# Audio tower: gated convolution, masked attention and three gated experts, four batches

A Trainium2 kernel in raw Bass, and a series of changes to it. Each change is traced through the code, then its result is given.

The kernel pipelines three stages over the batch: "M" (gated convolution, normalisation, first attention scores), "A" (the rest of attention) and "F" (three gated experts). `passes` unrolls a prologue (where `p.first` holds, called the first pass in the traces) and a `FIRST` pass, loops over `MID`, and drains with a last pass and an epilogue; each engine walks the same ordered list of step keys. The tensor engine fills a ring of three PSUM tensors and raises `filled`; the scalar or vector engine empties them and raises `emptied`. Weights arrive by DMAs counted on `w_in` and `w_all`, while constants are built at start-up by the Pool engine (`made`, `consts`) and the vector engine (`zeroed`). Every order between engines comes from an explicit semaphore wait, with most counts worked out by `Tally`.

## The inputs

The reference program's inputs, by name, type and shape:

~~~text
x: float32 [4, 750, 192]
L0_tok_W_in: float32 [384, 192]
L0_tok_conv_w: float32 [384, 1, 4]
L0_tok_conv_b: float32 [384]
L0_tok_W_x: float32 [384, 384]
L0_tok_W_z: float32 [384, 384]
L0_tok_W_out: float32 [192, 384]
L0_tok_gamma: float32 [192]
L0_tok_beta: float32 [192]
L0_attn_w_attn: float32 [576, 192]
L0_attn_b_attn: float32 [576]
L0_attn_w_proj: float32 [192, 192]
L0_attn_b_proj: float32 [192]
L0_ffn_Wqk: float32 [192, 384]
L0_ffn_bqk: float32 [384]
L0_ffn_Wv: float32 [3, 192, 64]
L0_ffn_bv: float32 [3, 64]
L0_ffn_conv_w: float32 [64, 1, 3]
L0_ffn_conv_b: float32 [64]
L0_ffn_glob: float32 [4, 64]
L0_ffn_pos_bias: float32 [64, 64]
L0_ffn_Wg1: float32 [192, 32]
L0_ffn_bg1: float32 [32]
L0_ffn_Wg2: float32 [32, 3]
L0_ffn_bg2: float32 [3]
L0_ffn_Wp: float32 [192, 192]
L0_ffn_bp: float32 [192]
~~~

## The kernel

This version passes the check below. Parts that the changes do not touch are left out, as marked.

~~~python
from contextlib import ExitStack
import concourse.bass as bass
from concourse import mybir
F32 = mybir.dt.float32
F32R = mybir.dt.float32r
BF16 = mybir.dt.bfloat16
ACT = mybir.ActivationFunctionType
ALU = mybir.AluOpType
AX = mybir.AxisListType
B, T, D = 4, 750, 192
DI = 2 * D
TAPS = 4
P, NT = 125, 6
KH, NK = 96, 2
MI = DI // 128
H, DH = 12, 16
HG, NG = 4, 3
E, HD, GH = 3, 64, 32
VS = 32
SPLIT = 500
C0 = 512 - SPLIT
RING = 3
NEG = -1.0e30
QPARTS = (0, 0, 0, 1, 1, 2)
KPARTS = (0, 1, 2, 0, 1, 0)
STACK = DH * len(QPARTS)
QRUNS = ((0, 3, 0, True), (3, 2, 1, True), (5, 1, 2, True))
KRUNS = ((0, 3, 0, False), (3, 2, 0, False), (5, 1, 0, False))
QK_ORDER = (0, NK, 1, NK + 1)
HT = H // NK
MPARTS = 2
LAG, END_LAG, TURN_LAG = 0, 1, 1
F_LEAD = 2
HOLD = 3
AHEAD = 5
M_HOLD = 2
TURN = 3
def cuts(a, z):
    return [(s, e) for s, e in ((a, min(z, SPLIT)), (max(a, SPLIT), z)) if s < e]
HEADS = {"s1": tuple(1024 // max(256, 1 << (P * (i + 1) - 1).bit_length()) for i in range(NT)),
         "s2": tuple(1024 // max(256, 1 << (P * (NT - i) - 1).bit_length()) for i in range(NT))}
def steps(st, kind, g):
    if st == "F":
        return [(st, kind, g, i, 0) for i in range(NT)]
    return [(st, kind, g, i, h) for i in range(NT) for h in range(0, HG, HEADS[kind][i])]
def heads_in_tiles(g):
    out = []
    for h in range(HG * g, HG * (g + 1)):
        if out and h // HT == out[-1][0]:
            out[-1][2] += 1
        else:
            out.append([h // HT, h % HT, 1, h - HG * g])
    return out
A_STEPS = len(steps("A", "s1", 0))
# ... lines 55 to 84 left out
GROUPS = [("A", 0), ("A", 1), ("F", 0), ("F", 1), ("F", 2), ("A", 2)]
SLOT = (0, 1, 1)
A1_AT, F_AT, A2_AT = A_STEPS, 2 * A_STEPS, 2 * A_STEPS + E * NT
EARLIEST = {("A", 1): lambda k: HOLD + k * (A_STEPS - HOLD - AHEAD) // A_STEPS,
# ... lines 89 to 123 left out
F_FROM, F_TO = 2, 38
M_FROM = 2
LD_AHEAD = 8
O_FROM = 6
# ... lines 128 to 154 left out
def checked(order):
    at = {k: n for n, k in enumerate(order)}
    assert at["A", "pv", NG - 1, NT - 1] < at["M", "v", 0]
    assert max(at[steps("A", "s2", 0)[-1]], at["M", "pw", 1]) < at["M", "ld", 0] < at["M", "s1", 0, 0, 0]
    assert at["A", "mt", NG - 1] < at["M", "s1", 0, 0, 0] and at["A", "s1", 2, 0, 0] > at["A", "ld", 2]
    if order is MID:
        assert max(at["F", "lo", 0, 2], at["F", "vg", NT // 2 - 1]) < at["M", "xt", 0]
        assert at["F", "g3"] < at["F", "yt", 0] and at["F", "lo", 0, 2] < at["F", "s1", 0, 0, 0]
    for st in "MAF":
        assert [k for k in order if k[0] == st] in ([], [k for k in MID if k[0] == st])
MID = order_of("MAF", F_TO)
PROLOGUE = [k for k in MID if k[0] == "M"]
FIRST = order_of("MA", M_FROM)
LAST = [k for k in MID if k[0] != "M"]
EPILOGUE = [k for k in MID if k[0] == "F"]
checked(MID)
checked(FIRST)
EMPTIER = {("M", n): "dve" for n in ("s1", "mt")}
# ... lines 173 to 178 left out
def in_ring(k):
    return k[:2] in EMPTIER
UNITS = {st: [k for k in MID if k[0] == st and in_ring(k)] for st in "MAF"}
FILL_AT = {k: n + 1 for ks in UNITS.values() for n, k in enumerate(ks)}
EMPTY_AT, EMPTY_PER = {}, {}
# ... lines 184 to 188 left out
SPLIT_AT = {n: c + 1 for c, n in enumerate(k[2] for k in MID if k[:2] == ("F", "hi"))}
class Tally:
    def __init__(self, sem, per, start=0):
        self.sem, self.per, self.start = sem, per, start
    def at(self, b, k):
        i, off = b
        return self.sem, i * self.per + (off * self.per + self.start + k)
class Pass:
    def __init__(self, order, i):
        self.order = order
        self.first = order is PROLOGUE
        self.b = {"M": (i, 2), "A": (i, 1), "F": (i, 0)}
        self.stages = {k[0] for k in order}
        self.groups = [g for g in GROUPS if g[0] in self.stages]
        self.products = [k for k in order if k[1] == "pv"]
        units = [k for k in order if in_ring(k)]
        self.slot = {k: n % RING for n, k in enumerate(units)}
        self.old = {k: units[n - RING] for n, k in enumerate(units) if n >= RING}
O_IN = 0
O_QK = O_IN + DI
O_V = O_QK + 2 * D
O_PROJ = O_V + D
O_FQK = O_PROJ + D
O_VG = O_FQK + 2 * D
O_WP = O_VG + D + GH
W96 = O_WP + D
O_X = 0
O_Z = O_X + DI
O_OUT = O_Z + DI
W128 = O_OUT + D
C_CONV = 0
C_QK = C_CONV + MI * (TAPS + 1)
C_FQK = C_QK + 2 * NK
C_FC = C_FQK + E
COLS = C_FC + 4
R_GAMMA = 0
R_BETA = R_GAMMA + D
R_BV = R_BETA + D
R_BPROJ = R_BV + D
R_BV2 = R_BPROJ + D
R_BG1 = R_BV2 + D
R_BP = R_BG1 + GH
R_WG2 = R_BP + D
R_BG2 = R_WG2 + E * GH
ROWS = R_BG2 + E
N_CONSTS = 4
CONSTS = (-0.5, 0.5, -1.0, D / (D - 1.0), 1e-6, 1e-5)
NSTAT = 2 * NT + 1
def audio_tower(nc, x, w96, w128, cols, rows, out):
    with ExitStack() as ctx:
        def sb(name, shape, dt=F32):
            return ctx.enter_context(nc.sbuf_tensor(name, shape, dt))
        def sem(name):
            return ctx.enter_context(nc.semaphore(name))
        def tally(name, per, start=0):
            return Tally(sem(name), per, start)
        W = sb("W", [KH, NK, W96])
        W3 = sb("W3", [128, MI, W128])
        Cc = sb("Cc", [128, COLS])
        R = sb("R", [P, ROWS])
        idf = sb("idf", [128, 128])
        idb = sb("idb", [128, 128], BF16)
        mask_q = sb("mask_q", [P, P + 1], BF16)
        mask_k = sb("mask_k", [P, P + 1], BF16)
        expo = sb("expo", [P, len(CONSTS), NT])
        xin = sb("xin", [P, NT, D])
        stats = sb("stats", [P, 3, NT, 6])
# ... lines 256 to 262 left out
        h1 = sb("h1", [P, NT, D])
        qs = sb("qs", [STACK + MPARTS, 2, HG, T], BF16)
        ks = sb("ks", [STACK + MPARTS, 2, HG, T], BF16)
        va_ = sb("vaug", [P, NT, H, VS])
        m3 = sb("m3", [P, 2, KH])
        mb = sb("mb", [P, HG * NT], BF16)
# ... lines 269 to 288 left out
        def over(tensors):
            with ExitStack() as stage:
                return [stage.enter_context(nc.sbuf_tensor(n, s, dt)) for n, s, dt in tensors]
# ... lines 292 to 302 left out
        stackd = nc.dram_tensor("stackd", [B, 2 * NK, len(QPARTS), KH, T], BF16, kind="Internal").ap()
        rowsd = nc.dram_tensor("rowsd", [NG, MPARTS * HG * NT, P], BF16, kind="Internal").ap()
        rowsf = nc.dram_tensor("rowsf", [E, 2 * NT, P], F32, kind="Internal").ap()
        ps = [ctx.enter_context(nc.psum_tensor(f"ps{n}", [128, 1024], F32)) for n in range(RING)]
        acc = ctx.enter_context(nc.psum_tensor("acc", [128, 1024], F32))
# ... lines 308 to 350 left out
        def ring(p, key):
            return ps[p.slot[key]]
        def filled_at(p, key):
            return filled[key[0]].at(p.b[key[0]], FILL_AT[key])
        def emptied_at(p, key):
            return emptied[key[0], EMPTIER[key[:2]]].at(p.b[key[0]], EMPTY_AT[key])
        def free_at(p, key):
            return emptied_at(p, p.old[key])
        def one(ap, b):
            i, off = b
            return ap[i + off:i + off + 1] if isinstance(i, int) else ap[off:][bass.ds(i, 1)]
        def passes(eng, run):
            run(Pass(PROLOGUE, -2), None)
            run(Pass(FIRST, -1), Pass(PROLOGUE, -2))
            with eng.Fori(0, B - 2) as i:
                run(Pass(MID, i), Pass(MID, i - 1))
            run(Pass(LAST, B - 2), Pass(MID, B - 3))
            run(Pass(EPILOGUE, B - 1), Pass(LAST, B - 2))
        M_END = ("M", "v", NT // 2 - 1)
        A_END = ("A", "p", NT // 2 - 1)
        F_END = ("F", "p2", NT // 2 - 1)
        @block.sync
        def _(sp):
            sp.dma_start(W[:, :, 0:DI], w96[:, :, 0:DI]).then_inc(w_in, 16)
            sp.dma_start(Cc[:, :], cols).then_inc(w_in, 16)
            def run(p, before):
                for key in p.order:
                    st, what = key[:2]
                    b = p.b[st]
                    if key == ("M", "x"):
                        if before:
                            sp.wait_ge(*filled_at(before, ("M", "xt", NK - 1)))
                        if "F" in p.stages:
                            sp.wait_ge(*stored.at(p.b["F"], 0))
                        sp.dma_start(xin[:, :, :], one(x, b).rearrange("o (n p) d -> p (o n) d", p=P)
                                     ).then_inc(x_in.sem, 16)
                    elif what == "pw":
                        n = key[2]
                        tile = QK_ORDER[n]
                        sp.wait_ge(*split.at(b, 4 * (n + 1)))
                        for r, count, part, spread in QRUNS if tile < NK else KRUNS:
                            src = parts[:, n % 2, part:part + 1, :].to_broadcast([KH, count, T]) if spread \
                                else parts[:, n % 2, part:part + count, :]
                            sp.dma_start(one(stackd, b)[:, tile, r:r + count].rearrange("o r p t -> p (o r) t"), src
                                         ).then_inc(stack_w[n].sem, 16)
                    elif what == "ld":
                        g = key[2]
                        if "A" in p.stages:
                            sp.wait_ge(*filled_at(p, steps("A", "s2", {"M0": 0, "A2": 1, "M1": NG - 1}[f"{st}{g}"])[-1]))
                        if st == "M":
                            for n in ((0, 1), (2, 3))[g]:
                                sp.wait_ge(*stack_w[n].at(b, 48))
                        for side, dst in enumerate((qs, ks)):
                            for tile, h, count, to in heads_in_tiles(g):
                                sp.dma_start(dst[0:STACK, SLOT[g], to:to + count, :],
                                             one(stackd, b)[:, side * NK + tile].rearrange(
                                                 "o r (i h) t -> (o r i) h t", h=HT)[:, h:h + count, :]
                                             ).then_inc(stack_r[g].sem, 16)
                    elif what == "md":
                        g = key[2]
                        sp.wait_ge(*emptied_at(p, (st, "mt", g)))
                        if st != "F":
                            sp.dma_start(rowsd[g], mrow[:, :]).then_inc(mrow_w[g].sem, 16)
                            sp.wait_ge(*mrow_w[g].at(b, 16))
                            sp.dma_start(qs[STACK:STACK + MPARTS, SLOT[g], :, :],
                                         rowsd[g].rearrange("(a h t) c -> a h (t c)", a=MPARTS, h=HG)
                                         ).then_inc(mrows[g].sem, 16)
                        else:
                            sp.dma_start(rowsf[g], mfrow[:, :].bitcast(F32)).then_inc(mfrow_w[g].sem, 16)
                            sp.wait_ge(*mfrow_w[g].at(b, 16))
                            sp.dma_start(qb[HD:HD + 2, g, :].bitcast(F32), rowsf[g].rearrange("(a t) c -> a (t c)", a=2)
                                         ).then_inc(mfrows[g].sem, 16)
                    elif what == "st":
                        sp.wait_ge(*emptied_at(p, F_END))
                        sp.dma_start(one(out, b)[:, 0:P * (NT - 1), :].rearrange("o (n p) d -> p (o n) d", p=P),
                                     xin[:, 0:NT - 1, :]).then_inc(stored.sem, 16)
                        sp.dma_start(one(out, b)[:, P * (NT - 1):T - 1, :].rearrange("o (n p) d -> p (o n) d", p=P - 1),
                                     xin[0:P - 1, NT - 1:NT, :]).then_inc(stored.sem, 16)
                    if p.first and key == ("M", "x"):
                        sp.dma_start(W3[:, :, :], w128).then_inc(w_all, 16)
                        sp.dma_start(R[:, :], rows).then_inc(w_all, 16)
                        sp.dma_start(W[:, :, DI:W96], w96[:, :, DI:W96]).then_inc(w_all, 16)
            passes(sp, run)
            sp.wait_ge(stored.sem, 32 * (B + 1))
        @block.tensor
        def _(pe):
            def turn(p, key, src):
                d = ring(p, key)
                for i in range(NT):
                    c = C0 + P * i
                    mm = nc.tensor.transpose(d[0:KH, c:c + P], src[:, i, :], idf[0:P, 0:P])
                return mm
            def by_feature(p, key, w, src, m):
                d = ring(p, key)
                n = len(w)
                for s, e in cuts(0, T):
                    for k in range(n):
                        mm = nc.tensor.matmul(d[0:m, C0 + s:C0 + e], w[k], src[k][:, s:e],
                                              start=(k == 0), stop=(k == n - 1))
                return mm
            def by_token(p, key, src, w, width):
                d = ring(p, key)
                n = len(w)
                for o in range(2):
                    i = 2 * key[2] + o
                    for k in range(n):
                        mm = nc.tensor.matmul(d[0:P, 512 * o:512 * o + width], src[k][:, P * i:P * (i + 1)], w[k],
                                              start=(k == 0), stop=(k == n - 1))
                return mm
# ... lines 460 to 498 left out
            def times_values(st, g, i):
                for s, e in cuts(P * i, T):
                    for h in range(HG if st == "A" else 1):
                        if st == "A":
                            w, m0, m1 = va_[:, i, HG * g + h, :], VS * h, VS * (h + 1)
                        else:
                            w, m0, m1 = v2[:, i, g, :], 0, HD + 1
                        mm = nc.tensor.matmul(acc[m0:m1, C0 + s:C0 + e], w, pt[:, i % 2, h, s:e],
                                              start=(i == 0), stop=(P * (i + 1) == e))
                return mm
            def result_turn(d, st, g):
                m = 128 if st == "A" else HD + 1
                for t in range(NT):
                    c = 512 * (t // 3) + 128 * (t % 3)
                    mm = nc.tensor.transpose(d[0:P, c:c + m], ysb[0:m, GROUPS.index((st, g)) % 2, P * t:P * (t + 1)],
                                             idf[0:m, 0:m])
                return mm
            def wk(o, n):
                return [W[:, k, o:o + n] for k in range(NK)]
            def tiles_of(t, n=NK):
                return [t[:, k, :] for k in range(n)]
            def run(p, before):
                if before:
                    pe.wait_ge(*emptied_at(before, M_END if "A" not in before.stages else A_END))
                for key in p.order:
                    st, what = key[:2]
                    b = p.b[st]
                    n = key[2] if len(key) > 2 else None
                    if in_ring(key) and key in p.old:
                        pe.wait_ge(*free_at(p, key))
                    if what == "xt":
                        pe.wait_ge(*x_in.at(b, 16))
                        mm = turn(p, key, xin[:, :, KH * n:KH * (n + 1)])
                    elif what == "xe":
                        pe.wait_ge(*emptied_at(p, ("M", "xt", NK - 1)))
                        mm = by_feature(p, key, wk(O_IN + 128 * n, 128), tiles_of(xT), 128)
                    elif what in ("xg", "zg"):
                        if p.first:
                            pe.wait_ge(w_all, 48)
                        pe.wait_ge(*mixed.at(b, MI))
                        o = 128 * n + (O_X if what == "xg" else O_Z)
                        mm = by_feature(p, key, [W3[:, k, o:o + 128] for k in range(MI)], tiles_of(cv, MI), 128)
                    elif what == "y":
                        pe.wait_ge(*gated.at(b, MI))
                        mm = by_token(p, key, [gT[:, k, 0:T] for k in range(MI)], [W3[:, k, O_OUT:O_OUT + D] for k in range(MI)], D)
                    elif what == "nt":
                        pe.wait_ge(*normed[1].at(b, 1))
                        mm = turn(p, key, hn[:, :, KH * n:KH * (n + 1)])
                    elif what == "qk":
                        pe.wait_ge(*emptied_at(p, ("M", "nt", NK - 1)))
                        mm = by_feature(p, key, wk(O_QK + KH * QK_ORDER[n], KH), tiles_of(nT), KH)
                    elif what == "v":
                        mm = by_token(p, key, tiles_of(nT), wk(O_V, D), D)
                    elif what == "s1":
                        if key[3:] == (0, 0):
                            if st != "F":
                                pe.wait_ge(*stack_r[n].at(b, stack_r[n].per))
                            else:
                                pe.wait_ge(*lo.at(b, SPLIT_AT[n]))
                        mm = maxima_scores(ring(p, key), *(key[:1] + key[2:]))
                    elif what == "mt":
                        if st != "F":
                            pe.wait_ge(*msplit.at(b, 2 * (n + 1)))
                            mm = nc.tensor.transpose(ring(p, key)[0:KH, C0:C0 + P], m3[:, n % 2, :], idf[0:P, 0:P])
                        else:
                            pe.wait_ge(*mfsplit.at(b, 2 * (n + 1)))
                            mm = nc.tensor.transpose(ring(p, key)[0:KH, C0:C0 + P], mf[:, n % 2, :], idf[0:P, 0:P])
                    elif what == "s2":
                        if key[3:] == (0, 0):
# ... lines 568 to 572 left out
                    elif what == "pv":
                        if key[3] == 0:
                            at = p.groups.index((st, n))
                            if at:
                                other, g = p.groups[at - 1]
                                pe.wait_ge(*y_out[other].at(p.b[other], g + 1))
                            if st == "A" and n == 0:
                                pe.wait_ge(*emptied[("M", "dve")].at(b, EMPTY_AT["M", "v", NT // 2 - 1]))
                            if st == "F" and n == 0:
                                pe.wait_ge(*emptied_at(p, ("F", "vg", NT // 2 - 1)))
                        pe.wait_ge(*emptied_at(p, [k for k in steps(st, "s2", n) if k[3] == key[3]][-1]))
# ... lines 584 to 600 left out
                        mm = by_token(p, key, tiles_of(nT2), wk(O_VG, D + GH), D + GH)
                    elif what == "o2":
                        pe.wait_ge(*emptied_at(p, ("F", "yt", E - 1)))
                        mm = turn(p, key, ynf[:, :, KH * n:KH * (n + 1)])
                    elif what == "p2":
                        pe.wait_ge(*emptied_at(p, ("F", "o2", NK - 1)))
                        mm = by_token(p, key, tiles_of(yT), wk(O_WP, D), D)
                    if in_ring(key):
                        mm.then_inc(filled[st].sem, 1)
            pe.wait_ge(consts, N_CONSTS)
            pe.wait_ge(zeroed, 6)
            pe.wait_ge(w_in, 32)
            passes(pe, run)
        @block.scalar
        def _(act):
            def run(p, before):
                def row(key, m=128):
                    return ring(p, key)[0:m, C0:C0 + T]
                for key in p.order:
                    st, what = key[:2]
                    b = p.b[st]
                    n = key[2] if len(key) > 2 else None
                    if in_ring(key) and EMPTIER[key[:2]] == "act":
                        act.wait_ge(*filled_at(p, key))
                    if what == "xt":
# ... lines 626 to 635 left out
                    elif what == "th":
# ... lines 637 to 639 left out
                        nc.scalar.activation(tg[:, n % 2, :], cv[:, n, :], ACT.Tanh, scale=0.5
                                             ).then_inc(tanhs.sem, 1)
                    elif what in ("xg", "zg"):
                        act.wait_ge(*filled_at(p, key))
                        if n:
# ... lines 645 to 720 left out
                    if in_ring(key) and EMPTIER[key[:2]] == "act":
                        ins.then_inc(emptied[st, "act"].sem, 1)
            act.wait_ge(w_in, 32)
            passes(act, run)
        @block.vector
        def _(dve):
            def tiles(ap):
                return ap.unsqueeze(1).to_broadcast([P, NT, ap.shape[-1]])
            def moments(b, n, src):
                for t in range(NT):
                    nc.vector.bn_stats(stats[:, n, t, :], src[:, t, :]).then_inc(stat[n].sem, 1)
                dve.wait_ge(*stat[n].at(b, NT))
                nc.vector.memset(begun[:, n:n + 1], 0.0).then_inc(stat[n].sem, 1)
                for t in range(NT):
                    nc.vector.bn_aggr(mv[:, n, t, :], stats[:, n, t:t + 1, :]).then_inc(stat[n].sem, 1)
            def normalise(n, dst, src):
                for t in range(NT):
                    last = nc.vector.tensor_scalar(dst[:, t, :], src[:, t, :], mv[:, n, t, 0:1], rs[:, n, t:t + 1],
                                                   ALU.subtract, ALU.mult)
                last.then_inc(normed[n].sem, 1)
            def gate(b, part):
                def step(k, ins):
                    ins.then_inc(gate_v.sem, 1)
                    if k not in (4, 7, 16):
                        dve.wait_ge(*gate_v.at(b, k))
                def over(ap):
                    return ap.unsqueeze(2).to_broadcast([P, NT, E])
# ... lines 748 to 769 left out
                    step(9, nc.vector.tensor_tensor(z[:, 5, :, 0], q[2], q[1], ALU.is_le))
                    step(10, nc.vector.tensor_tensor(z[:, 4, :, 2], c[4], z[:, 5, :, 0], ALU.mult))
                    step(11, nc.vector.tensor_scalar(z[:, 6], z[:, 4], -1.0, 1.0, ALU.mult, ALU.add))
                    dve.wait_ge(*gate_a.at(b, 2))
                    step(12, nc.vector.tensor_tensor(z[:, 8], z[:, 3], z[:, 6], ALU.mult))
                    step(13, nc.vector.tensor_reduce(zs[:, 0], z[:, 8], AX.X, ALU.add))
                    step(14, nc.vector.reciprocal(zs[:, 1], zs[:, 0]))
                    step(15, nc.vector.tensor_tensor(z[:, 10], z[:, 8], over(zs[:, 1]), ALU.mult))
                    step(16, nc.vector.tensor_copy(z[:, 9, :, 0], zs[:, 0]))
            def run(p, before):
                def pair(key, w):
                    return ring(p, key)[0:P, :].rearrange("p (o c) -> p o c", o=2)[:, :, 0:w]
                for key in p.order:
                    st, what = key[:2]
                    b = p.b[st]
                    n = key[2] if len(key) > 2 else None
                    if in_ring(key) and EMPTIER[key[:2]] == "dve":
                        dve.wait_ge(*filled_at(p, key))
                    if what == "pad":
                        dve.wait_ge(*emptied_at(p, ("M", "xt", NK - 1)))
                        nc.vector.memset(xe[:, :, 0:1], 0.0)
                        nc.vector.memset(xe[:, :, T + 1:T + TAPS - 1], 0.0).then_inc(padded.sem, 1)
                    elif st == "M" and what == "cv":
                        if key[3] == 0:
                            dve.wait_ge(*emptied_at(p, ("M", "xe", n)))
                        dve.wait_ge(*padded.at(b, 1))
                        k = key[3]
                        w = C_CONV + (TAPS + 1) * n
                        if k == 0:
                            nc.vector.tensor_scalar(cv[:, n, :], xe[:, n, 0:T], Cc[:, w:w + 1],
                                                    Cc[:, w + TAPS:w + TAPS + 1], ALU.mult, ALU.add
                                                    ).then_inc(tap.sem, 1)
                        else:
                            dve.wait_ge(*tap.at(b, TAPS * n + k))
                            nc.vector.scalar_tensor_tensor(cv[:, n, :], xe[:, n, k:k + T], Cc[:, w + k:w + k + 1],
                                                           cv[:, n, :], ALU.mult, ALU.add).then_inc(tap.sem, 1)
                    elif what == "h":
                        dve.wait_ge(*tanhs.at(b, n + 1))
                        nc.vector.scalar_tensor_tensor(cv[:, n, :], tg[:, n % 2, :], 1.0, cv[:, n, :],
                                                       ALU.add, ALU.mult).then_inc(mixed.sem, 1)
                    elif what in ("xg", "zg"):
                        o = what == "zg"
                        dve.wait_ge(*tanhs.at(b, MI + 2 * n + o + 1))
                        if o and n >= 2:
                            dve.wait_ge(*gated.at(b, n - 1))
                        ins = nc.vector.scalar_tensor_tensor(sg[:, n % 2, :] if o else gT[:, n, 0:T], tg[:, o, :], 1.0,
                                                             ring(p, key)[:, C0:C0 + T], ALU.add, ALU.mult)
                    elif what == "m0":
                        dve.wait_ge(*emptied_at(p, ("M", "y", NT // 2 - 1)))
                        moments(b, 0, y)
                    elif what == "n0":
                        dve.wait_ge(*stat[0].at(b, NSTAT))
                        for t in range(NT):
                            last = nc.vector.scalar_tensor_tensor(t1[:, t, :], y[:, t, :], mv[:, 0, t, 0:1],
                                                                  R[:, R_GAMMA:R_GAMMA + D], ALU.subtract, ALU.mult)
                        last.then_inc(affine.sem, 1)
                        dve.wait_ge(*var[0].at(b, 4))
                        dve.wait_ge(*affine.at(b, 1))
# ... lines 828 to 836 left out
                    elif what == "n1":
                        dve.wait_ge(*var[1].at(b, 2))
                        normalise(1, hn, h0)
                    elif what == "sp":
                        k = key[3]
                        whole, part, rest = f[:, n % 2, :], parts[:, n % 2], fr[:, :]
# ... lines 843 to 965 left out
                    elif what == "p2":
# ... lines 967 to 972 left out
                        ins = nc.vector.tensor_tensor(xin[:, 2 * n:2 * n + 2, :], pair(key, D), h1[:, 2 * n:2 * n + 2, :],
                                                      ALU.add)
                    if in_ring(key) and EMPTIER[key[:2]] == "dve":
                        ins.then_inc(emptied[st, "dve"].sem, 1)
                    if what == "s1" and st != "F" and key == steps(st, "s1", n)[-1]:
                        dve.wait_ge(*emptied_at(p, key))
                        c = HG * NT
                        nc.vector.tensor_copy(mb[:, :], m3[:, n % 2, 0:c]).then_inc(msplit.sem, 1)
                        dve.wait_ge(*msplit.at(b, 2 * n + 1))
                        nc.vector.tensor_tensor(m3[:, n % 2, c:2 * c], m3[:, n % 2, 0:c], mb[:, :], ALU.subtract
                                                ).then_inc(msplit.sem, 1)
                    elif what == "s1" and st == "F" and key[3] == NT - 1:
                        dve.wait_ge(*emptied_at(p, key))
                        nc.vector.tensor_copy(mfr[:, :], mf[:, n % 2, 0:NT]).then_inc(mfsplit.sem, 1)
                        dve.wait_ge(*mfsplit.at(b, 2 * n + 1))
                        nc.vector.tensor_tensor(mf[:, n % 2, NT:2 * NT], mf[:, n % 2, 0:NT], mfr[:, :], ALU.subtract
                                                ).then_inc(mfsplit.sem, 1)
            nc.vector.memset(begun[:, :], 0.0).then_inc(stored.sem, 32)
            nc.vector.memset(m3[:, :, :], 0.0).then_inc(zeroed, 1)
            nc.vector.memset(mf[:, :, :], 0.0).then_inc(zeroed, 1)
            nc.vector.memset(va_[:, :, :, :], 0.0).then_inc(zeroed, 1)
            nc.vector.memset(qb[HD:KH, :, :].bitcast(F32), 0.0).then_inc(zeroed, 1)
            dve.wait_ge(zeroed, 4)
            nc.vector.memset(va_[:, :, :, DH:DH + 1], 1.0).then_inc(zeroed, 1)
            nc.vector.memset(v2[:, :, :, HD:HD + 1], 1.0).then_inc(zeroed, 1)
            dve.wait_ge(w_in, 32)
            dve.wait_ge(w_all, 48)
            dve.wait_ge(zeroed, 6)
            passes(dve, run)
        @block.gpsimd
        def _(pool):
            def select(dst, base, step, channel, fill, op=ALU.is_ge):
                nc.gpsimd.affine_select(out=dst, in_=dst, compare_op=op, fill=fill, base=base,
                                        pattern=[[step, dst.shape[-1]]], channel_multiplier=channel
                                        ).then_inc(consts, 1)
            def tiles(ap):
                return ap.unsqueeze(1).to_broadcast([P, NT, ap.shape[-1]])
            def run(p, before):
                for key in p.order:
                    st, what = key[:2]
                    b = p.b[st]
                    if what == "b0":
                        if "A" in before.stages:
                            pool.wait_ge(*emptied_at(before, A_END))
                        pool.wait_ge(*affine.at(b, 2))
                        nc.gpsimd.tensor_tensor(h0b[:, :, :], h0[:, :, :], tiles(R[:, R_BPROJ:R_BPROJ + D]), ALU.add
                                                ).then_inc(h0b_ok.sem, 1)
                    elif what == "g":
                        n = key[2]
                        pool.wait_ge(*emptied_at(p, ("M", "zg", n)))
                        nc.gpsimd.tensor_tensor(gT[:, n, 0:T], gT[:, n, 0:T], sg[:, n % 2, :], ALU.mult
                                                ).then_inc(gated.sem, 1)
                    elif what == "r0":
                        pool.wait_ge(*stat[0].at(b, NSTAT))
                        nc.gpsimd.tensor_tensor(va[:, 0, :], mv[:, 0, :, 1], expo[:, 3, :], ALU.mult
                                                ).then_inc(var[0].sem, 1)
                        pool.wait_ge(*var[0].at(b, 1))
                        nc.gpsimd.tensor_tensor(sd[:, :], va[:, 0, :], expo[:, 1, :], ALU.pow).then_inc(var[0].sem, 1)
                        pool.wait_ge(*var[0].at(b, 2))
                        nc.gpsimd.tensor_tensor(sde[:, :], sd[:, :], expo[:, 4, :], ALU.add).then_inc(var[0].sem, 1)
                        pool.wait_ge(*var[0].at(b, 3))
                        nc.gpsimd.tensor_tensor(rs[:, 0, :], sde[:, :], expo[:, 2, :], ALU.pow).then_inc(var[0].sem, 1)
                    elif what in ("r1", "rs"):
                        n = 1 if what == "r1" else 2
                        pool.wait_ge(*stat[n].at(b, NSTAT))
                        nc.gpsimd.tensor_tensor(va[:, n, :], mv[:, n, :, 1], expo[:, 5, :], ALU.add
                                                ).then_inc(var[n].sem, 1)
                        pool.wait_ge(*var[n].at(b, 1))
                        nc.gpsimd.tensor_tensor(rs[:, n, :], va[:, n, :], expo[:, 0, :], ALU.pow
                                                ).then_inc(var[n].sem, 1)
                    elif what == "bo":
                        pool.wait_ge(*normed[2].at(b, 1))
                        nc.gpsimd.tensor_tensor(h1[:, :, :], h1[:, :, :], tiles(R[:, R_BP:R_BP + D]), ALU.add
                                                ).then_inc(h1b_ok.sem, 1)
                    elif what == "gp":
                        pool.wait_ge(*relu.at(b, 1))
                        for e in range(E):
                            nc.gpsimd.tensor_tensor(gm[:, e], gt[:, 1], tiles(R[:, R_WG2 + GH * e:R_WG2 + GH * (e + 1)]),
                                                    ALU.mult).then_inc(gate_p.sem, 1)
            for t in (idf, idb, mask_q, mask_k):
                nc.gpsimd.memset(t[:, :], 0.0).then_inc(made, 1)
            for n, v in enumerate(CONSTS):
                nc.gpsimd.memset(expo[:, n, :], v).then_inc(made, 1)
            n = 4 + len(CONSTS)
            pool.wait_ge(made, n)
            nc.gpsimd.memset(kb[HD:KH, :, :].bitcast(F32), 0.0).then_inc(made, 1)
            pool.wait_ge(made, n + 1)
            nc.gpsimd.memset(ks[STACK:STACK + MPARTS, :, :, :], -1.0).then_inc(made, 1)
            pool.wait_ge(made, n + 2)
            nc.gpsimd.memset(kb[HD:HD + 2, :, :].bitcast(F32), -1.0).then_inc(made, 1)
            pool.wait_ge(made, n + 3)
            select(idf[:, :], 0, -1, 1, 1.0, ALU.not_equal)
            select(idb[:, :], 0, -1, 1, 1.0, ALU.not_equal)
            select(mask_q[:, :], 0, -1, 1, NEG)
            select(mask_k[:, :], -1, 1, -1, NEG)
            passes(pool, run)
def kernel(x, **w):
    import numpy as np
    import concourse.bacc as bacc
    from concourse.bass_utils import run_bass_kernel_spmd
    w = {k[3:]: np.asarray(v) for k, v in w.items()}
    x = np.ascontiguousarray(x)
    def contract(mats, n, p):
        a = np.concatenate(mats, axis=1)
        return np.ascontiguousarray(a.reshape(n, p, -1).transpose(1, 0, 2))
    wqk, bqk = w["ffn_Wqk"], w["ffn_bqk"]
    both = [wqk[:, HD * n:HD * (n + 1)] for e in range(E) for n in (e, E + e)]
    qk = np.arange(2 * D).reshape(2 * NK, HT, DH).transpose(0, 2, 1).reshape(-1)
    w96 = contract([w["tok_W_in"].T, w["attn_w_attn"][qk].T, w["attn_w_attn"][2 * D:].T, w["attn_w_proj"].T, *both,
                    *w["ffn_Wv"], w["ffn_Wg1"], w["ffn_Wp"]], NK, KH)
    w128 = contract([w["tok_W_x"].T, w["tok_W_z"].T, w["tok_W_out"].T], MI, 128)
    cols = np.zeros((128, COLS), np.float32)
    conv = np.concatenate([w["tok_conv_w"][:, 0, :], w["tok_conv_b"][:, None]], axis=1)
    cols[:, C_CONV:C_QK] = conv.reshape(MI, 128, TAPS + 1).transpose(1, 0, 2).reshape(128, -1)
    cols[:KH, C_QK:C_FQK] = w["attn_b_attn"][qk].reshape(2 * NK, KH).T
    cols[:, C_FQK:C_FC] = bqk.reshape(2, E, HD).transpose(0, 2, 1).reshape(128, E)
    cols[:HD, C_FC:C_FC + 3] = w["ffn_conv_w"][:, 0, :]
    cols[:HD, C_FC + 3] = w["ffn_conv_b"]
    row = np.concatenate([w["tok_gamma"], w["tok_beta"], w["attn_b_attn"][2 * D:], w["attn_b_proj"],
                          w["ffn_bv"].reshape(-1), w["ffn_bg1"], w["ffn_bp"],
                          w["ffn_Wg2"].T.reshape(-1), w["ffn_bg2"]])
    rows = np.ascontiguousarray(np.broadcast_to(row, (P, ROWS)))
    nc = bacc.Bacc("TRN2", target_bir_lowering=False, num_devices=1)
    arrays = {"x_dram": x, "w96_dram": w96, "w128_dram": w128, "cols_dram": cols, "rows_dram": rows}
    aps = [nc.dram_tensor(n, a.shape, mybir.dt.from_np(a.dtype), kind="ExternalInput").ap()
           for n, a in arrays.items()]
    out = nc.dram_tensor("out_dram", (B, T - 1, D), F32, kind="ExternalOutput").ap()
    audio_tower(nc, *aps, out)
    r = run_bass_kernel_spmd(nc, [arrays], core_ids=[0])
    return r.results[0]["out_dram"]
~~~

## The check

Each version is built for the chip and then run in the instruction-level simulator with its race detector on. The run must end, and the outputs must be finite and agree with the reference within bounds. A version can fail by a data race (a PSUM bank conflict among them), a semaphore race, a deadlock, NaN or inf, wrong values, a read of memory that it has not written, or a refusal by the build. The simulator fills memory that was never written with NaN and refuses most reads of bytes that still belong to an earlier tile.

## Change 1, to the kernel above

~~~diff
--- before.py
+++ after.py
@@ -607,9 +607,7 @@
                         mm = by_token(p, key, tiles_of(yT), wk(O_WP, D), D)
                     if in_ring(key):
                         mm.then_inc(filled[st].sem, 1)
-            pe.wait_ge(consts, N_CONSTS)
-            pe.wait_ge(zeroed, 6)
-            pe.wait_ge(w_in, 32)
+            pe.wait_ge(consts, 1)
             passes(pe, run)
         @block.scalar
         def _(act):
~~~

The tensor engine's three start-up waits, on consts for N_CONSTS, zeroed for 6 and w_in for 32, become one wait on consts for 1. Two things are to be checked: whether a count of 1 on consts means that idf is complete before the first transpose reads it, and whether later waits order the writes of W, idb, the masks and the zeroed buffers before the tensor engine's first reads of them.

Pool issues `select(idf[:, :], 0, -1, 1, 1.0, ALU.not_equal)` first of four selects, after `pool.wait_ge(made, n + 3)`; each adds 1 to `consts` on completion. By the Trainium skill's GPSIMD Engine Reference, each core takes instructions in turn and an instruction completes once all eight cores have finished it. A later select therefore cannot complete before idf's, and a count of 1 means idf is done. The "xt" transposes read only idf and xin, and xin has `x_in`.

W is first read by "xe", in columns 0:DI. It waits for `emptied_at(p, ("M", "xt", NK - 1))`, raised by the scalar or vector engine, and both wait for `w_in` 32 before `passes`. "xg" waits for `w_all` 48.

The steps up to "y" read no mask, idb, ks or zeroed buffer. "nt" then waits for `normed[1]`. The vector engine raises it after `zeroed` 6 and after `var[1]` reaches 2, which Pool raises behind all its start-up instructions. Both places hold.

Verdict: it passes the check.

Result: the version passed the check.

## Change 2, to the kernel above

~~~diff
--- before.py
+++ after.py
@@ -996,8 +996,6 @@
             nc.vector.memset(va_[:, :, :, DH:DH + 1], 1.0).then_inc(zeroed, 1)
             nc.vector.memset(v2[:, :, :, HD:HD + 1], 1.0).then_inc(zeroed, 1)
             dve.wait_ge(w_in, 32)
-            dve.wait_ge(w_all, 48)
-            dve.wait_ge(zeroed, 6)
             passes(dve, run)
         @block.gpsimd
         def _(pool):
~~~

The vector engine no longer waits for w_all to reach 48 and zeroed to reach 6 before it enters passes. Two things are to be checked: whether the load of R is ordered before the vector engine's first read of R by waits that remain, and whether the start-up memsets of m3, mf, va_, qb and v2 are ordered before every later access to those buffers.

The vector engine first reads R in "n0", at `R[:, R_GAMMA:R_GAMMA + D]`. "n0" follows "m0", which waits for the last "y" product to be emptied. The tensor engine issues "y" only after `gated` reaches MI = 3, and each of those counts needs an emptied "zg" product. At "xg" and "zg" of the first pass the tensor engine executes `pe.wait_ge(w_all, 48)`. W3, R and the rest of W add 16 each, so 48 means all three have landed. R is complete before "n0".

The six start-up memsets still raise `zeroed` to 6, with `dve.wait_ge(zeroed, 4)` between va_'s zeros and its ones. The tensor engine keeps `pe.wait_ge(zeroed, 6)` before its first product. The vector engine's "pad" step waits for the emptied "xt" product, and "cv" waits for `padded`, so its work in `passes` follows all six memsets. Scalar and sync steps that touch these buffers depend on products or on counts derived from them. m3, mf, va_, qb and v2 are ordered.

Verdict: it passes the check.

Result: the version passed the check.

## Change 3, on top of change 1

This one passes the check and is taken as given; some later changes start from it.

~~~diff
--- before.py
+++ after.py
@@ -774,6 +774,21 @@
                     step(14, nc.vector.reciprocal(zs[:, 1], zs[:, 0]))
                     step(15, nc.vector.tensor_tensor(z[:, 10], z[:, 8], over(zs[:, 1]), ALU.mult))
                     step(16, nc.vector.tensor_copy(z[:, 9, :, 0], zs[:, 0]))
+            def constant_parts(k):
+                if k == 0:
+                    nc.vector.memset(m3[:, :, :], 0.0).then_inc(zeroed, 1)
+                    nc.vector.memset(mf[:, :, :], 0.0).then_inc(zeroed, 1)
+                elif k == 1:
+                    nc.vector.memset(va_[:, :, :, :], 0.0).then_inc(zeroed, 1)
+                elif k == 2:
+                    nc.vector.memset(qb[HD:KH, :, :].bitcast(F32), 0.0).then_inc(zeroed, 1)
+                elif k == 3:
+                    nc.vector.memset(kb[HD:KH, :, :].bitcast(F32), 0.0).then_inc(zeroed, 1)
+                elif k == 5:
+                    dve.wait_ge(zeroed, 5)
+                    nc.vector.memset(kb[HD:HD + 2, :, :].bitcast(F32), -1.0).then_inc(zeroed, 1)
+                    nc.vector.memset(va_[:, :, :, DH:DH + 1], 1.0).then_inc(zeroed, 1)
+                    nc.vector.memset(v2[:, :, :, HD:HD + 1], 1.0).then_inc(zeroed, 1)
             def run(p, before):
                 def pair(key, w):
                     return ring(p, key)[0:P, :].rearrange("p (o c) -> p o c", o=2)[:, :, 0:w]
~~~

## Change 4, on top of change 1

~~~diff
--- before.py
+++ after.py
@@ -231,8 +231,8 @@
 R_WG2 = R_BP + D
 R_BG2 = R_WG2 + E * GH
 ROWS = R_BG2 + E
-N_CONSTS = 4
 CONSTS = (-0.5, 0.5, -1.0, D / (D - 1.0), 1e-6, 1e-5)
+N_CONSTS, N_MADE = 4, 7 + len(CONSTS)
 NSTAT = 2 * NT + 1
 def audio_tower(nc, x, w96, w128, cols, rows, out):
     with ExitStack() as ctx:
@@ -371,8 +371,6 @@
         F_END = ("F", "p2", NT // 2 - 1)
         @block.sync
         def _(sp):
-            sp.dma_start(W[:, :, 0:DI], w96[:, :, 0:DI]).then_inc(w_in, 16)
-            sp.dma_start(Cc[:, :], cols).then_inc(w_in, 16)
             def run(p, before):
                 for key in p.order:
                     st, what = key[:2]
@@ -427,6 +425,8 @@
                         sp.dma_start(one(out, b)[:, P * (NT - 1):T - 1, :].rearrange("o (n p) d -> p (o n) d", p=P - 1),
                                      xin[0:P - 1, NT - 1:NT, :]).then_inc(stored.sem, 16)
                     if p.first and key == ("M", "x"):
+                        sp.dma_start(W[:, :, 0:DI], w96[:, :, 0:DI]).then_inc(w_in, 16)
+                        sp.dma_start(Cc[:, :], cols).then_inc(w_in, 16)
                         sp.dma_start(W3[:, :, :], w128).then_inc(w_all, 16)
                         sp.dma_start(R[:, :], rows).then_inc(w_all, 16)
                         sp.dma_start(W[:, :, DI:W96], w96[:, :, DI:W96]).then_inc(w_all, 16)
@@ -530,6 +530,8 @@
                         pe.wait_ge(*x_in.at(b, 16))
                         mm = turn(p, key, xin[:, :, KH * n:KH * (n + 1)])
                     elif what == "xe":
+                        if p.first:
+                            pe.wait_ge(w_in, 32)
                         pe.wait_ge(*emptied_at(p, ("M", "xt", NK - 1)))
                         mm = by_feature(p, key, wk(O_IN + 128 * n, 128), tiles_of(xT), 128)
                     elif what in ("xg", "zg"):
@@ -551,6 +553,10 @@
                         mm = by_token(p, key, tiles_of(nT), wk(O_V, D), D)
                     elif what == "s1":
                         if key[3:] == (0, 0):
+                            if p.first:
+                                pe.wait_ge(consts, N_CONSTS)
+                                pe.wait_ge(made, N_MADE)
+                                pe.wait_ge(zeroed, 6)
                             if st != "F":
                                 pe.wait_ge(*stack_r[n].at(b, stack_r[n].per))
                             else:
@@ -813,6 +819,9 @@
                         ins = nc.vector.scalar_tensor_tensor(sg[:, n % 2, :] if o else gT[:, n, 0:T], tg[:, o, :], 1.0,
                                                              ring(p, key)[:, C0:C0 + T], ALU.add, ALU.mult)
                     elif what == "m0":
+                        if p.first:
+                            dve.wait_ge(w_all, 48)
+                            dve.wait_ge(zeroed, 6)
                         dve.wait_ge(*emptied_at(p, ("M", "y", NT // 2 - 1)))
                         moments(b, 0, y)
                     elif what == "n0":
@@ -994,8 +1003,6 @@
             nc.vector.memset(va_[:, :, :, DH:DH + 1], 1.0).then_inc(zeroed, 1)
             nc.vector.memset(v2[:, :, :, HD:HD + 1], 1.0).then_inc(zeroed, 1)
             dve.wait_ge(w_in, 32)
-            dve.wait_ge(w_all, 48)
-            dve.wait_ge(zeroed, 6)
             passes(dve, run)
         @block.gpsimd
         def _(pool):
@@ -1047,19 +1054,17 @@
                         for e in range(E):
                             nc.gpsimd.tensor_tensor(gm[:, e], gt[:, 1], tiles(R[:, R_WG2 + GH * e:R_WG2 + GH * (e + 1)]),
                                                     ALU.mult).then_inc(gate_p.sem, 1)
-            for t in (idf, idb, mask_q, mask_k):
+            nc.gpsimd.memset(idf[:, :], 0.0).then_inc(made, 1)
+            pool.wait_ge(made, 1)
+            select(idf[:, :], 0, -1, 1, 1.0, ALU.not_equal)
+            for t in (idb, mask_q, mask_k):
                 nc.gpsimd.memset(t[:, :], 0.0).then_inc(made, 1)
             for n, v in enumerate(CONSTS):
                 nc.gpsimd.memset(expo[:, n, :], v).then_inc(made, 1)
-            n = 4 + len(CONSTS)
-            pool.wait_ge(made, n)
+            nc.gpsimd.memset(ks[STACK:STACK + MPARTS, :, :, :], -1.0).then_inc(made, 1)
             nc.gpsimd.memset(kb[HD:KH, :, :].bitcast(F32), 0.0).then_inc(made, 1)
-            pool.wait_ge(made, n + 1)
-            nc.gpsimd.memset(ks[STACK:STACK + MPARTS, :, :, :], -1.0).then_inc(made, 1)
-            pool.wait_ge(made, n + 2)
+            pool.wait_ge(made, N_MADE - 1)
             nc.gpsimd.memset(kb[HD:HD + 2, :, :].bitcast(F32), -1.0).then_inc(made, 1)
-            pool.wait_ge(made, n + 3)
-            select(idf[:, :], 0, -1, 1, 1.0, ALU.not_equal)
             select(idb[:, :], 0, -1, 1, 1.0, ALU.not_equal)
             select(mask_q[:, :], 0, -1, 1, NEG)
             select(mask_k[:, :], -1, 1, -1, NEG)
~~~

The first loads of W and Cc move behind xin's, the Pool engine's set-up is reordered with idf first, and start-up waits move to the "xe", "s1" and "m0" steps. Two things are to be checked: whether the waits on made order both memsets of kb and cover expo's first read, and whether each constant and weight is complete before its first reader on every engine.

On `made`, idf gives 1, idb and the masks bring 4, the six expo memsets 10, ks 11 and `kb[HD:KH]` 12. `pool.wait_ge(made, N_MADE - 1)` asks for 12 before `kb[HD:HD + 2]` is written, so kb's two memsets are ordered, and "r0" reads expo after it.

The first readers have their waits: "xe" `w_in` 32, "xg" `w_all` 48, "s1" `consts` 4, `made` 13 and `zeroed` 6, "m0" `w_all` 48.

The fault lies inside Pool. The expo memsets start at partition 0, so core 6 writes partitions 96–111. The ks memset starts at STACK = 16 × 6 = 96. By the Trainium skill's GPSIMD Engine Reference, cores split each instruction in blocks of 16 and enter the next without waiting for each other. The kernel above waits on `made` between Pool memsets of different buffers that start at partitions 0, 64 and 96, which fits blocks counted from an instruction's own first partition. Core 0, which can reach 96–111, then takes the ks memset. The last wait before it is `pool.wait_ge(made, 1)`. Cores 0 and 6 can then write one 16-partition block together, which can corrupt data or hang Pool although the buffers differ. `kb[HD:KH]` and the select after `kb[HD:HD + 2]` repeat this, but ks is issued first.

Verdict: it fails with a data race.

Result: the version failed with a data race.

~~~text
RaceCondition: Serialization hazard (Pool instruction with Q7 core 6 writing SBUF partitions 96-111 then Pool instruction with Q7 core 0 writing SBUF partitions 96-111): the earlier instruction is Pool instruction #16 and engine Pool is only synchronized with Pool instructions through #5 when the current instruction issues; two Q7 cores both reading, or both writing, the same 16 SBUF partitions at the same time can corrupt data and hang the Pool engine (seen on trn2 hardware). Make the Pool engine wait for the earlier instruction's completion before it issues the current one.
Earlier instruction:
I-7166 :  PL Memset out=[dt.float32@expo_set+30:[[36, 125], [1, 6]]] mode=Const constant=925353388  update:S[made]++1
Current instruction:
[cut]
~~~

## Change 5, on top of change 3

~~~diff
--- before.py
+++ after.py
@@ -231,8 +231,8 @@
 R_WG2 = R_BP + D
 R_BG2 = R_WG2 + E * GH
 ROWS = R_BG2 + E
-N_CONSTS = 4
 CONSTS = (-0.5, 0.5, -1.0, D / (D - 1.0), 1e-6, 1e-5)
+N_CONSTS, N_MADE = 5, 4 + len(CONSTS)
 NSTAT = 2 * NT + 1
 def audio_tower(nc, x, w96, w128, cols, rows, out):
     with ExitStack() as ctx:
@@ -371,8 +371,6 @@
         F_END = ("F", "p2", NT // 2 - 1)
         @block.sync
         def _(sp):
-            sp.dma_start(W[:, :, 0:DI], w96[:, :, 0:DI]).then_inc(w_in, 16)
-            sp.dma_start(Cc[:, :], cols).then_inc(w_in, 16)
             def run(p, before):
                 for key in p.order:
                     st, what = key[:2]
@@ -427,6 +425,8 @@
                         sp.dma_start(one(out, b)[:, P * (NT - 1):T - 1, :].rearrange("o (n p) d -> p (o n) d", p=P - 1),
                                      xin[0:P - 1, NT - 1:NT, :]).then_inc(stored.sem, 16)
                     if p.first and key == ("M", "x"):
+                        sp.dma_start(W[:, :, 0:DI], w96[:, :, 0:DI]).then_inc(w_in, 16)
+                        sp.dma_start(Cc[:, :], cols).then_inc(w_in, 16)
                         sp.dma_start(W3[:, :, :], w128).then_inc(w_all, 16)
                         sp.dma_start(R[:, :], rows).then_inc(w_all, 16)
                         sp.dma_start(W[:, :, DI:W96], w96[:, :, DI:W96]).then_inc(w_all, 16)
@@ -530,6 +530,8 @@
                         pe.wait_ge(*x_in.at(b, 16))
                         mm = turn(p, key, xin[:, :, KH * n:KH * (n + 1)])
                     elif what == "xe":
+                        if p.first:
+                            pe.wait_ge(w_in, 32)
                         pe.wait_ge(*emptied_at(p, ("M", "xt", NK - 1)))
                         mm = by_feature(p, key, wk(O_IN + 128 * n, 128), tiles_of(xT), 128)
                     elif what in ("xg", "zg"):
@@ -796,6 +798,8 @@
                     st, what = key[:2]
                     b = p.b[st]
                     n = key[2] if len(key) > 2 else None
+                    if p.first and what in ("xg", "zg"):
+                        constant_parts(2 * n + (what == "zg"))
                     if in_ring(key) and EMPTIER[key[:2]] == "dve":
                         dve.wait_ge(*filled_at(p, key))
                     if what == "pad":
@@ -828,6 +832,9 @@
                         ins = nc.vector.scalar_tensor_tensor(sg[:, n % 2, :] if o else gT[:, n, 0:T], tg[:, o, :], 1.0,
                                                              ring(p, key)[:, C0:C0 + T], ALU.add, ALU.mult)
                     elif what == "m0":
+                        if p.first:
+                            dve.wait_ge(w_all, 48)
+                            dve.wait_ge(zeroed, 8)
                         dve.wait_ge(*emptied_at(p, ("M", "y", NT // 2 - 1)))
                         moments(b, 0, y)
                     elif what == "n0":
@@ -1001,16 +1008,7 @@
                         nc.vector.tensor_tensor(mf[:, n % 2, NT:2 * NT], mf[:, n % 2, 0:NT], mfr[:, :], ALU.subtract
                                                 ).then_inc(mfsplit.sem, 1)
             nc.vector.memset(begun[:, :], 0.0).then_inc(stored.sem, 32)
-            nc.vector.memset(m3[:, :, :], 0.0).then_inc(zeroed, 1)
-            nc.vector.memset(mf[:, :, :], 0.0).then_inc(zeroed, 1)
-            nc.vector.memset(va_[:, :, :, :], 0.0).then_inc(zeroed, 1)
-            nc.vector.memset(qb[HD:KH, :, :].bitcast(F32), 0.0).then_inc(zeroed, 1)
-            dve.wait_ge(zeroed, 4)
-            nc.vector.memset(va_[:, :, :, DH:DH + 1], 1.0).then_inc(zeroed, 1)
-            nc.vector.memset(v2[:, :, :, HD:HD + 1], 1.0).then_inc(zeroed, 1)
             dve.wait_ge(w_in, 32)
-            dve.wait_ge(w_all, 48)
-            dve.wait_ge(zeroed, 6)
             passes(dve, run)
         @block.gpsimd
         def _(pool):
@@ -1062,22 +1060,20 @@
                         for e in range(E):
                             nc.gpsimd.tensor_tensor(gm[:, e], gt[:, 1], tiles(R[:, R_WG2 + GH * e:R_WG2 + GH * (e + 1)]),
                                                     ALU.mult).then_inc(gate_p.sem, 1)
-            for t in (idf, idb, mask_q, mask_k):
+            nc.gpsimd.memset(idf[:, :], 0.0).then_inc(made, 1)
+            pool.wait_ge(made, 1)
+            select(idf[:, :], 0, -1, 1, 1.0, ALU.not_equal)
+            for t in (idb, mask_q, mask_k):
                 nc.gpsimd.memset(t[:, :], 0.0).then_inc(made, 1)
             for n, v in enumerate(CONSTS):
                 nc.gpsimd.memset(expo[:, n, :], v).then_inc(made, 1)
-            n = 4 + len(CONSTS)
-            pool.wait_ge(made, n)
-            nc.gpsimd.memset(kb[HD:KH, :, :].bitcast(F32), 0.0).then_inc(made, 1)
-            pool.wait_ge(made, n + 1)
-            nc.gpsimd.memset(ks[STACK:STACK + MPARTS, :, :, :], -1.0).then_inc(made, 1)
-            pool.wait_ge(made, n + 2)
-            nc.gpsimd.memset(kb[HD:HD + 2, :, :].bitcast(F32), -1.0).then_inc(made, 1)
-            pool.wait_ge(made, n + 3)
-            select(idf[:, :], 0, -1, 1, 1.0, ALU.not_equal)
+            pool.wait_ge(made, N_MADE)
             select(idb[:, :], 0, -1, 1, 1.0, ALU.not_equal)
             select(mask_q[:, :], 0, -1, 1, NEG)
             select(mask_k[:, :], -1, 1, -1, NEG)
+            pool.wait_ge(consts, N_CONSTS - 1)
+            nc.gpsimd.memset(ks[STACK:STACK + MPARTS, :, :, :], -1.0).then_inc(consts, 1)
+            pool.wait_ge(consts, N_CONSTS)
             passes(pool, run)
 def kernel(x, **w):
     import numpy as np
~~~

The vector engine's start-up memsets move into constant_parts calls at the first pass's "xg" and "zg" steps, kb's memsets included; weight loads follow xin, and ks is filled after the selects. Two things are to be checked: whether zeroed reaches the 5 and 8 waited for, in the order of the calls, and whether the masks, idb and ks are ordered before the tensor engine's reads.

The calls pass `2 * n + (what == "zg")`, and the vector engine's waits on `tanhs`, `MI + 2 * n + o + 1`, count those steps 4 to 9 in that same order. k = 0 zeroes m3 and mf, 1 va_, 2 qb and 3 kb, which makes 5; k = 4 matches no branch. k = 5 waits for 5 and issues three memsets, making 8. "m0" needs "y", "y" needs `gated` 3, and that needs the last "zg", so all eight memsets are issued before "m0" waits for 8. The first scores come later, behind `normed[1]`.

Pool waits for `made` 1 + 3 + 6 = 10, and the selects of idb and the masks bring `consts` to 4. Pool waits for 4, fills ks, waits for 5 and enters `passes`. The two waits also fence the ks write at partition 96 from instructions that start at partition 0.

Pool's "g" therefore follows every constant that Pool builds, and the tensor engine's "y" waits for `gated`. Before "y" it reads idf, covered by `consts` 1, and W and W3, covered by `w_in` 32 at "xe" and `w_all` 48 at "xg".

Verdict: it passes the check.

Result: the version passed the check.

## Change 6, on top of change 3

~~~diff
--- before.py
+++ after.py
@@ -231,8 +231,8 @@
 R_WG2 = R_BP + D
 R_BG2 = R_WG2 + E * GH
 ROWS = R_BG2 + E
-N_CONSTS = 4
 CONSTS = (-0.5, 0.5, -1.0, D / (D - 1.0), 1e-6, 1e-5)
+N_CONSTS, N_MADE = 4, 4 + len(CONSTS)
 NSTAT = 2 * NT + 1
 def audio_tower(nc, x, w96, w128, cols, rows, out):
     with ExitStack() as ctx:
@@ -371,8 +371,6 @@
         F_END = ("F", "p2", NT // 2 - 1)
         @block.sync
         def _(sp):
-            sp.dma_start(W[:, :, 0:DI], w96[:, :, 0:DI]).then_inc(w_in, 16)
-            sp.dma_start(Cc[:, :], cols).then_inc(w_in, 16)
             def run(p, before):
                 for key in p.order:
                     st, what = key[:2]
@@ -427,6 +425,8 @@
                         sp.dma_start(one(out, b)[:, P * (NT - 1):T - 1, :].rearrange("o (n p) d -> p (o n) d", p=P - 1),
                                      xin[0:P - 1, NT - 1:NT, :]).then_inc(stored.sem, 16)
                     if p.first and key == ("M", "x"):
+                        sp.dma_start(W[:, :, 0:DI], w96[:, :, 0:DI]).then_inc(w_in, 16)
+                        sp.dma_start(Cc[:, :], cols).then_inc(w_in, 16)
                         sp.dma_start(W3[:, :, :], w128).then_inc(w_all, 16)
                         sp.dma_start(R[:, :], rows).then_inc(w_all, 16)
                         sp.dma_start(W[:, :, DI:W96], w96[:, :, DI:W96]).then_inc(w_all, 16)
@@ -530,6 +530,8 @@
                         pe.wait_ge(*x_in.at(b, 16))
                         mm = turn(p, key, xin[:, :, KH * n:KH * (n + 1)])
                     elif what == "xe":
+                        if p.first:
+                            pe.wait_ge(w_in, 32)
                         pe.wait_ge(*emptied_at(p, ("M", "xt", NK - 1)))
                         mm = by_feature(p, key, wk(O_IN + 128 * n, 128), tiles_of(xT), 128)
                     elif what in ("xg", "zg"):
@@ -551,6 +553,10 @@
                         mm = by_token(p, key, tiles_of(nT), wk(O_V, D), D)
                     elif what == "s1":
                         if key[3:] == (0, 0):
+                            if p.first:
+                                pe.wait_ge(consts, N_CONSTS)
+                                pe.wait_ge(made, N_MADE)
+                                pe.wait_ge(zeroed, 9)
                             if st != "F":
                                 pe.wait_ge(*stack_r[n].at(b, stack_r[n].per))
                             else:
@@ -784,11 +790,13 @@
                     nc.vector.memset(qb[HD:KH, :, :].bitcast(F32), 0.0).then_inc(zeroed, 1)
                 elif k == 3:
                     nc.vector.memset(kb[HD:KH, :, :].bitcast(F32), 0.0).then_inc(zeroed, 1)
-                elif k == 5:
+                elif k == 4:
                     dve.wait_ge(zeroed, 5)
                     nc.vector.memset(kb[HD:HD + 2, :, :].bitcast(F32), -1.0).then_inc(zeroed, 1)
                     nc.vector.memset(va_[:, :, :, DH:DH + 1], 1.0).then_inc(zeroed, 1)
                     nc.vector.memset(v2[:, :, :, HD:HD + 1], 1.0).then_inc(zeroed, 1)
+                else:
+                    nc.vector.memset(ks[STACK:STACK + MPARTS, :, :, :], -1.0).then_inc(zeroed, 1)
             def run(p, before):
                 def pair(key, w):
                     return ring(p, key)[0:P, :].rearrange("p (o c) -> p o c", o=2)[:, :, 0:w]
@@ -796,6 +804,8 @@
                     st, what = key[:2]
                     b = p.b[st]
                     n = key[2] if len(key) > 2 else None
+                    if p.first and what in ("xg", "zg"):
+                        constant_parts(2 * n + (what == "zg"))
                     if in_ring(key) and EMPTIER[key[:2]] == "dve":
                         dve.wait_ge(*filled_at(p, key))
                     if what == "pad":
@@ -828,6 +838,9 @@
                         ins = nc.vector.scalar_tensor_tensor(sg[:, n % 2, :] if o else gT[:, n, 0:T], tg[:, o, :], 1.0,
                                                              ring(p, key)[:, C0:C0 + T], ALU.add, ALU.mult)
                     elif what == "m0":
+                        if p.first:
+                            dve.wait_ge(w_all, 48)
+                            dve.wait_ge(zeroed, 9)
                         dve.wait_ge(*emptied_at(p, ("M", "y", NT // 2 - 1)))
                         moments(b, 0, y)
                     elif what == "n0":
@@ -1001,16 +1014,7 @@
                         nc.vector.tensor_tensor(mf[:, n % 2, NT:2 * NT], mf[:, n % 2, 0:NT], mfr[:, :], ALU.subtract
                                                 ).then_inc(mfsplit.sem, 1)
             nc.vector.memset(begun[:, :], 0.0).then_inc(stored.sem, 32)
-            nc.vector.memset(m3[:, :, :], 0.0).then_inc(zeroed, 1)
-            nc.vector.memset(mf[:, :, :], 0.0).then_inc(zeroed, 1)
-            nc.vector.memset(va_[:, :, :, :], 0.0).then_inc(zeroed, 1)
-            nc.vector.memset(qb[HD:KH, :, :].bitcast(F32), 0.0).then_inc(zeroed, 1)
-            dve.wait_ge(zeroed, 4)
-            nc.vector.memset(va_[:, :, :, DH:DH + 1], 1.0).then_inc(zeroed, 1)
-            nc.vector.memset(v2[:, :, :, HD:HD + 1], 1.0).then_inc(zeroed, 1)
             dve.wait_ge(w_in, 32)
-            dve.wait_ge(w_all, 48)
-            dve.wait_ge(zeroed, 6)
             passes(dve, run)
         @block.gpsimd
         def _(pool):
@@ -1062,19 +1066,14 @@
                         for e in range(E):
                             nc.gpsimd.tensor_tensor(gm[:, e], gt[:, 1], tiles(R[:, R_WG2 + GH * e:R_WG2 + GH * (e + 1)]),
                                                     ALU.mult).then_inc(gate_p.sem, 1)
-            for t in (idf, idb, mask_q, mask_k):
+            nc.gpsimd.memset(idf[:, :], 0.0).then_inc(made, 1)
+            pool.wait_ge(made, 1)
+            select(idf[:, :], 0, -1, 1, 1.0, ALU.not_equal)
+            for t in (idb, mask_q, mask_k):
                 nc.gpsimd.memset(t[:, :], 0.0).then_inc(made, 1)
             for n, v in enumerate(CONSTS):
                 nc.gpsimd.memset(expo[:, n, :], v).then_inc(made, 1)
-            n = 4 + len(CONSTS)
-            pool.wait_ge(made, n)
-            nc.gpsimd.memset(kb[HD:KH, :, :].bitcast(F32), 0.0).then_inc(made, 1)
-            pool.wait_ge(made, n + 1)
-            nc.gpsimd.memset(ks[STACK:STACK + MPARTS, :, :, :], -1.0).then_inc(made, 1)
-            pool.wait_ge(made, n + 2)
-            nc.gpsimd.memset(kb[HD:HD + 2, :, :].bitcast(F32), -1.0).then_inc(made, 1)
-            pool.wait_ge(made, n + 3)
-            select(idf[:, :], 0, -1, 1, 1.0, ALU.not_equal)
+            pool.wait_ge(made, N_MADE)
             select(idb[:, :], 0, -1, 1, 1.0, ALU.not_equal)
             select(mask_q[:, :], 0, -1, 1, NEG)
             select(mask_k[:, :], -1, 1, -1, NEG)
~~~

The start-up memsets, ks and kb included, move to constant_parts calls at the first pass's "xg" and "zg" steps, weight loads follow xin, and "s1" and "m0" gain start-up waits. Two things are to be checked: whether the calls' order brings zeroed to 5 before that wait and to 9 by "m0", and whether Pool's wait on made covers what its selects and passes read.

The index `2 * n + (what == "zg")` follows the order in which the vector engine's `tanhs` waits, `MI + 2 * n + o + 1`, count the steps. k = 0 zeroes m3 and mf, then come va_, qb and kb at k = 1, 2 and 3: 5 increments. k = 4 waits for 5, so the zeros of kb and va_ are complete before their -1.0 and 1.0, and adds three, making 8. k = 5 takes the `else`, fills `ks[STACK:STACK + MPARTS]` and makes 9. "m0" stands after the last "zg", since "y" needs `gated` 3, so its wait for 9 is fed by issued memsets. `w_all` 48 there precedes the read of R in "n0".

Pool waits for `made` 1 before idf's select. Three more memsets and six for expo bring 10, and `pool.wait_ge(made, N_MADE)` asks for 10. The selects read idb and the masks, "r0" reads expo, and all are inside that count. Every start-up instruction left on Pool begins at partition 0, so each core keeps its own partitions. "s1" waits for `consts` 4, `made` 10 and `zeroed` 9, none of which needs "s1"; "xe" waits for `w_in` 32.

Verdict: it passes the check.

Result: the version passed the check.
